# A change to a kernel

A Trainium2 kernel in raw Bass. Each change is traced through the code before it is run; then its result is given, and at the end why.

## The inputs

From the reference program:

~~~python
kernel_name = 'mk_gnn_preln_d4_gnn_r32_2ae8ce'
~~~

The reference program's inputs, by name, type and shape:

~~~text
x: float32 [3125, 128]
src: int32 [53125]
dst: int32 [53125]
edge_weight: float32 [53125]
L0_gnn_W: float32 [128, 128]
L0_gnn_b: float32 [128]
L1_gnn_fw1: float32 [5, 32, 128]
L1_gnn_fb1: float32 [5, 128]
L1_gnn_fw2: float32 [5, 128, 128]
L1_gnn_fb2: float32 [5, 128]
L1_gnn_lin1_w: float32 [5, 128, 128]
L1_gnn_lin2_w: float32 [5, 128, 128]
L1_gnn_lin2_b: float32 [5, 128]
L1_gnn_ln_g: float32 [5, 128]
L1_gnn_ln_b: float32 [5, 128]
L2_gnn_gate_w: float32 [1, 256]
L2_gnn_gate_b: float32 [1]
L3_gnn_W: float32 [128, 128]
L3_gnn_b: float32 [128]
~~~

## The kernel

This version passes the check below. Parts that the changes do not touch are left out, as marked.

~~~python
from contextlib import ExitStack
import math
import concourse.bass as bass
from concourse import mybir
F32 = mybir.dt.float32
I32 = mybir.dt.int32
ALU = mybir.AluOpType
ACT = mybir.ActivationFunctionType
AX = mybir.AxisListType.X
P = 128
N_NODES = 3125
N_EDGES = 53125
D = 128
DEPTH = 5
RADIAL = 32
CUTOFF = 5.0
EPS = 1e-5
LN2 = math.log(2.0)
CH = 8
GROUP = CH * P
Q = 4
GROUPS = -(-N_EDGES // GROUP)
TURNS = GROUPS // Q
assert GROUPS == TURNS * Q
LAST = N_EDGES - (GROUPS - 1) * GROUP
LAST_P, LAST_J = LAST // CH, LAST % CH
WIN = 80
TILES = -(-N_NODES // P)
BT = 5
BATCHES = TILES // BT
assert TILES == BATCHES * BT
BN = BT * P
NPAD = TILES * P
TAIL = N_NODES - (TILES - 1) * P
MAX_PASSES = -(-N_NODES // WIN)
POOL_MEANS = (3, 4)
POOL_BATCHES = (1, 3)
ROW2 = D + 4
def build(nc, a, out):
    ctx = ExitStack()
    with ctx:
        def sb(name, shape, dt=F32):
            return ctx.enter_context(nc.sbuf_tensor(name, shape, dt))
        def pb(name):
            return ctx.enter_context(nc.psum_tensor(name, [P, 2 * 512], F32))
        def sem(name):
            return ctx.enter_context(nc.semaphore(name))
        table = nc.dram_tensor("table", [NPAD, D], F32, kind="Internal").ap()
        table2 = nc.dram_tensor("table2", [NPAD, ROW2], F32, kind="Internal").ap()
        ident = sb("ident", [P, P])
        ones = sb("ones", [P, P])
        neg_ln2 = sb("neg_ln2", [P, P])
        one_dth = sb("one_dth", [P, P])
        win_i = sb("win_i", [P, WIN], I32)
        win = sb("win", [P, WIN])
        pass_i = sb("pass_i", [P, MAX_PASSES], I32)
        pass_at = sb("pass_at", [P, MAX_PASSES])
        offset_i = sb("offset_i", [P, 1], I32)
        neg_offset = sb("neg_offset", [P, 1])
        src_i = sb("src_i", [P, (GROUPS + Q) * CH], I32)
        dst_i = sb("dst_i", [P, GROUPS * CH], I32)
        w_e = sb("w_e", [P, GROUPS * CH])
        c_e = sb("c_e", [P, GROUPS * CH])
        c_t = sb("c_t", [P, GROUPS * CH])
        turns_i = sb("turns_i", [P, GROUPS * CH], I32)
        dst0 = sb("dst0", [P, GROUPS * CH])
        dst_rel = sb("dst_rel", [P, GROUPS * CH])
        least = sb("least", [GROUPS, 1])
        most = sb("most", [GROUPS, 1])
        least_b = sb("least_b", [GROUPS, P])
        span_b = sb("span_b", [GROUPS, P])
        base0 = sb("base0", [P, GROUPS])
        base_f = sb("base_f", [P, GROUPS])
        base_i = sb("base_i", [P, GROUPS], I32)
        span_max = sb("span_max", [P, 1])
        pass_hit = sb("pass_hit", [P, MAX_PASSES])
        passes_f = sb("passes_f", [P, 1])
        passes_i = sb("passes_i", [P, 1], I32)
        basis = sb("basis", [P, TURNS * GROUP])
        staged_src = sb("staged_src", [P, Q, CH], I32)
        rows = sb("rows", [P, Q, CH, ROW2])
        table_rows = rows[:, :, :, :].rearrange("p q j w -> p (q j) w")
        onehot = sb("onehot", [P, CH, WIN])
        scatter = sb("scatter", [P, CH, WIN])
        gate = sb("gate", [P, CH, WIN])
        work = sb("work", [P, 4, 2, 512])
        slog = work[:, 0, :, :]
        hidden = work[:, 1, :, :]
        filt = work[:, 2, :, :]
        msg = work[:, 3, :, :]
        node_work = work[:, :, :, :].rearrange("p a h e -> p (a h e)")
        pos = sb("pos", [P, NPAD])
        x = sb("x", [P, TILES, D])
        y = sb("y", [P, TILES, D])
        agg = sb("agg", [P, NPAD + WIN])
        deg = sb("deg", [P, NPAD + WIN])
        dst_row = agg[0:GROUPS, 0:GROUP].bitcast(I32)
        score = basis[:, 0:NPAD + WIN]
        deg_col = sb("deg_col", [P, TILES])
        dcol = sb("dcol", [P, TILES])
# ... lines 101 to 120 left out
        lin1 = sb("lin1", [P, DEPTH, D])
        lin2 = sb("lin2", [P, DEPTH, D])
        lb2 = sb("lb2", [P, DEPTH, D])
        ln_g = sb("ln_g", [P, DEPTH, D])
        ln_b = sb("ln_b", [P, DEPTH, D])
        ln_gT = sb("ln_gT", [P, DEPTH])
        ln_bT = sb("ln_bT", [P, DEPTH])
        row_b = sb("row_b", [P, DEPTH, D])
        row_b_l = sb("row_b_l", [P, D])
        gate_w = sb("gate_w", [P, 2])
        gate_wb = sb("gate_wb", [P, P])
        gate_b = sb("gate_b", [P, 1])
        fb1_ln2, lnb_wide, glin = (pos[:, n * DEPTH * D:(n + 1) * DEPTH * D].rearrange("p (l d) -> p l d", d=D)
                                   for n in range(3))
        pA, pB, pC, pD = pb("pA"), pb("pB"), pb("pC"), pb("pD")
        turned_ps = (pA, pB)
        rows_ps = (pC, pD)
        edges_loaded = sem("edges_loaded")
        x_loaded = [sem(f"x_loaded{b}") for b in range(BATCHES)]
        x_pad_set = sem("x_pad_set")
        loaded = sem("loaded")
        pads_set = sem("pads_set")
        pool_own = sem("pool_own")
        consts_made = sem("consts_made")
        dve_own = sem("dve_own")
        act_own = sem("act_own")
        spans_spread = sem("spans_spread")
        windows_ps = sem("windows_ps")
        w_turned = sem("w_turned")
        w_taken = sem("w_taken")
        sums_ps = sem("sums_ps")
# ... lines 152 to 155 left out
        gathers = [sem(f"gathers{q}") for q in range(Q)]
        gathered = [sem(f"gathered{q}") for q in range(Q)]
        staged = [sem(f"staged{q}") for q in range(Q)]
        first_dma = sem("first_dma")
        table_dma = sem("table_dma")
        table_ready = sem("table_ready")
        scatter_full = sem("scatter_full")
        sum_full = sem("sum_full")
        sum_free = sem("sum_free")
        gate_in = sem("gate_in")
        gate_full = sem("gate_full")
        filter_ready = sem("filter_ready")
# ... lines 168 to 202 left out
        stored = sem("stored")
        def per_chunk(tile, at):
            return tile[:, bass.ds(at, CH)].unsqueeze(2).broadcast_to([P, CH, WIN])
        def over_chunks(row):
            return row.unsqueeze(1).broadcast_to([P, CH, WIN])
        def over_tiles(row, n=BT):
            return row.unsqueeze(1).broadcast_to([P, n, D])
        def per_tile(col):
            return col.unsqueeze(2).broadcast_to([P, BT, D])
        def tiles(tile, b):
            return tile[:, b * BT:(b + 1) * BT, :]
        def as_tiles(ps):
            return ps[:, 0:BN].rearrange("p (k d) -> p k d", d=D)
        def nodes(b):
            return slice(b * BN, (b + 1) * BN)
        def tile_nodes(b, k):
            return slice((b * BT + k) * P, (b * BT + k + 1) * P)
        def table_part(tab, b):
            return tab[b * BN:(b + 1) * BN, :].rearrange("(t p) d -> p t d", p=P)
        def own_of(eng, done):
            def own(ins):
                ins.then_inc(done, 1)
                eng.wait_ge(done, 1)
                eng.sem_inc(done, -1)
            return own
        def statistics(dve, state, b):
            own = own_of(dve, dve_own)
            for t in range(b * BT, (b + 1) * BT):
                ins = dve.bn_stats(stats[:, t, :], state[:, t, :])
            own(ins)
            for t in range(b * BT, (b + 1) * BT):
                ins = dve.bn_aggr(mv[:, t, :], stats[:, t, :])
            return ins
        def inverse_root(dve, root, arg):
            own = own_of(dve, dve_own)
            dve.sem_inc(var_full, 1)
            dve.wait_ge(guess_full, 1)
            dve.sem_inc(guess_full, -1)
            tmp = newton[:, :]
            own(dve.scalar_tensor_tensor(tmp, root, -0.5, root, ALU.mult, ALU.mult))
            own(dve.tensor_tensor(tmp, tmp, arg, ALU.mult))
            own(dve.scalar_tensor_tensor(root, tmp, 1.5, root, ALU.add, ALU.mult))
        def deviations(dve):
            own_of(dve, dve_own)(dve.tensor_scalar(var[:, :], mv[:, :, 1], EPS, None, ALU.add))
            inverse_root(dve, rstd[:, :], var[:, :])
        def guess_root(act, root, arg):
            own = own_of(act, act_own)
            act.wait_ge(var_full, 1)
            act.sem_inc(var_full, -1)
            own(act.activation(root, arg, ACT.Ln))
            act.activation(root, root, ACT.Exp, scale=-0.5).then_inc(guess_full, 1)
        def centring_ready(dve, b):
            own = own_of(dve, dve_own)
            own(dve.tensor_scalar(neg_mean[:, b * BT:(b + 1) * BT], mv[:, b * BT:(b + 1) * BT, 0], -1.0, None, ALU.mult))
            dve.sem_inc(centre_in, 1)
        def centre_relu(act, dst, b, done):
            act.wait_ge(centre_in, 1)
            act.sem_inc(centre_in, -1)
            for k in range(BT):
                t = b * BT + k
                ins = act.activation(tiles(dst, b)[:, k, 0:D], x[:, t, :], ACT.Relu, bias=neg_mean[:, t:t + 1])
            ins.then_inc(done, 1)
        def scaled_table(dve):
            for b in range(BATCHES):
                part = tiles(table_rows, b)[:, :, 0:D]
                dve.wait_ge(centred, 1)
                dve.sem_inc(centred, -1)
                dve.tensor_tensor(part, part, per_tile(rstd[:, b * BT:(b + 1) * BT]), ALU.mult).then_inc(tab_full, 1)
        def write_table(act, tab, width, b):
            act.dma_start(table_part(tab, b), tiles(table_rows, b)[:, :, 0:width]).then_inc(table_dma, 16)
        def table_written(act):
            act.wait_ge(table_dma, 16 * BATCHES)
            act.sem_inc(table_dma, -16 * BATCHES)
            act.sem_inc(table_ready, 1)
        def written_by_vector(act, tab, width):
            for b in range(BATCHES):
                act.wait_ge(tab_full, 1)
                act.sem_inc(tab_full, -1)
                write_table(act, tab, width, b)
            table_written(act)
        with nc.Block() as block:
            @block.sync
            def _(sp):
                def load(dst, src, done=edges_loaded):
                    sp.dma_start(dst, src).then_inc(done, 16)
                full = (GROUPS - 1) * GROUP
                sp.wait_ge(pads_set, 1)
                def edges(dst, src):
                    load(dst[:, 0:(GROUPS - 1) * CH].rearrange("p (g j) -> p g j", j=CH),
                         src[0:full].rearrange("(g p j) -> p g j", p=P, j=CH))
                    load(dst[0:LAST_P, (GROUPS - 1) * CH:GROUPS * CH],
                         src[full:full + LAST_P * CH].rearrange("(p j) -> p j", j=CH))
                    load(dst[LAST_P:LAST_P + 1, (GROUPS - 1) * CH:(GROUPS - 1) * CH + LAST_J],
                         src[full + LAST_P * CH:N_EDGES].rearrange("(a j) -> a j", a=1))
# ... lines 297 to 303 left out
                load(src_i[:, GROUPS * CH:(GROUPS + Q) * CH].rearrange("p (g j) -> p g j", j=CH),
                     a["src"][0:Q * GROUP].rearrange("(g p j) -> p g j", p=P, j=CH))
                def load_weight(dst, src, turned=False):
                    sp.dma_start(dst, src, allow_slow_non_contiguous=turned).then_inc(loaded, 16)
                load_weight(w0[:, :], a["L0_gnn_W"])
                load_weight(w3[:, :], a["L3_gnn_W"])
# ... lines 310 to 323 left out
            N_EDGE_LOADS = 3 + 9 + 1
            N_LOADS = 4 + Q + 4 + 4 + 4
# ... lines 326 to 340 left out
            def _(pool):
                pool.memset(ident[:, :], 0.0).then_inc(pool_own, 1)
                pool.iota(win_i[:, :], pattern=[[1, WIN]], base=0, channel_multiplier=0)
                pool.iota(pass_i[:, :], pattern=[[WIN, MAX_PASSES]], base=0, channel_multiplier=0)
                pool.iota(offset_i[:, :], pattern=[[0, 1]], base=0, channel_multiplier=1)
                pool.wait_ge(pool_own, 1)
                pool.sem_inc(pool_own, -1)
                pool.affine_select(out=ident[:, :], in_=ident[:, :], compare_op=ALU.not_equal, fill=1.0,
                                   base=0, pattern=[[-1, P]], channel_multiplier=1).then_inc(consts_made, 1)
            @block.tensor
            def _(pe):
                pe.wait_ge(spans_spread, 1)
                pe.wait_ge(consts_made, 1)
                pe.matmul(pA[:, 0:GROUPS], least_b[:, :], ident[0:GROUPS, 0:GROUPS], start=True, stop=True)
                pe.matmul(pB[:, 0:GROUPS], span_b[:, :], ident[0:GROUPS, 0:GROUPS], start=True, stop=True)\
                  .then_inc(windows_ps, 1)
            @block.vector
            def _(dve):
                own = own_of(dve, dve_own)
                dve.memset(x[:, TILES - 1, :], 0.0).then_inc(x_pad_set, 1)
                dve.memset(src_i[:, :], 0)
                dve.memset(dst_i[:, :], -1)
                dve.memset(w_e[:, :], 0.0).then_inc(pads_set, 1)
                dve.memset(ones[:, :], 1.0)
                dve.memset(neg_ln2[:, :], -LN2)
                dve.memset(one_dth[:, :], 1.0 / D)
                dve.memset(fw1_q[:, :, :], 0.0)
                dve.memset(basis[(Q - 1) * RADIAL:P, (TURNS - 1) * GROUP + LAST:TURNS * GROUP], 0.0)
                dve.memset(deg[:, :], 0.0)
                dve.memset(rows[:, :, :, D:ROW2], 0.0)
                dve.wait_ge(consts_made, 1)
                dve.tensor_copy(win[:, :], win_i[:, :])
                dve.tensor_copy(pass_at[:, :], pass_i[:, :])
                own(dve.tensor_scalar(offset_i[:, :], offset_i[:, :], RADIAL - 1, None, ALU.bitwise_and))
                dve.tensor_scalar(neg_offset[:, :], offset_i[:, :], -CUTOFF / (RADIAL - 1), None, ALU.mult)
                for b in range(BATCHES):
                    dve.wait_ge(x_loaded[b], 16 if b < BATCHES - 1 else 32)
                    own(statistics(dve, x, b))
                    centring_ready(dve, b)
                deviations(dve)
# ... lines 381 to 386 left out
                own(dve.tensor_tensor(most[:, :], most[:, :], least[:, :], ALU.subtract))
                dve.tensor_copy(least_b[:, :], least[:, 0:1].broadcast_to([GROUPS, P]))
                dve.tensor_copy(span_b[:, :], most[:, 0:1].broadcast_to([GROUPS, P])).then_inc(spans_spread, 1)
                dve.tensor_copy(dst0[:, :], dst_i[:, :])
                dve.wait_ge(windows_ps, 1)
# ... lines 392 to 398 left out
        with nc.Block() as block:
# ... lines 400 to 415 left out
            def _(pool):
# ... lines 417 to 431 left out
                def means():
                    pool.wait_ge(agg_whole, 1)
                    pool.sem_inc(agg_whole, -1)
                    for b in POOL_MEANS:
                        pool.tensor_tensor(pos[:, nodes(b)], agg[:, nodes(b)], deg[:, nodes(b)], ALU.mult).then_inc(mean_full, 1)
                gather(table, D)
                with pool.Fori(0, DEPTH - 1):
                    gather(table, D)
                    means()
                    for b in POOL_BATCHES:
                        pool.wait_ge(scaled, 1)
                        pool.sem_inc(scaled, -1)
                        part = tiles(table_rows, b)[:, :, 0:D]
                        pool.tensor_tensor(part, part, over_tiles(row_b_l[:, :]), ALU.add).then_inc(tab_full_pool, 1)
                gather(table, D)
                means()
# ... lines 448 to 450 left out
            def _(pe):
                n_pass = pe.value_load(passes_i[0:1, 0:1], min_val=1, max_val=MAX_PASSES)
                def prepare_weights():
                    pe.wait_ge(loaded, 16 * N_LOADS)
                    pe.transpose(pA[:, 0:P], w0[:, :], ident[:, :])
                    pe.transpose(pB[:, 0:P], w3[:, :], ident[:, :]).then_inc(w_turned, 1)
                    pe.wait_ge(w_taken, 1)
                    pe.sem_inc(w_taken, -1)
                    for l in range(DEPTH):
                        pe.matmul(pA[:, l * D:(l + 1) * D], fb1_ln2[:, l, :], fw2[:, l, :], start=True, stop=True)
                        last = pe.matmul(pB[:, l * D:(l + 1) * D], neg_ln2[:, :], lin2[:, l, :], start=True, stop=True)
                    last.then_inc(sums_ps, 1)
                    pe.wait_ge(fold_in, 1)
                    pe.sem_inc(fold_in, -1)
                    for l in range(1, DEPTH):
                        pe.matmul(pA[:, l * D:(l + 1) * D], lnb_wide[:, l, :], lin1[:, l, :], start=True, stop=True)
                        last = pe.matmul(pB[:, l * D:(l + 1) * D], one_dth[:, :], glin[:, l, :], start=True, stop=True)
                    last.then_inc(fold_ps, 1)
                def plain_edges(degrees=False):
                    with pe.Fori(0, n_pass):
                        with pe.Fori(0, TURNS):
                            for q in range(Q):
                                pe.wait_ge(scatter_full, 1)
                                pe.sem_inc(scatter_full, -1)
                                pe.wait_ge(sum_free, 1)
                                pe.sem_inc(sum_free, -1)
                                if degrees:
                                    for j in range(CH):
                                        pe.matmul(pD[:, 0:WIN], ones[:, :], onehot[:, j, :],
                                                  start=(j == 0), stop=(j == CH - 1))
                                for j in range(CH):
                                    mm = pe.matmul(pC[:, 0:WIN], rows[:, q, j, 0:D], scatter[:, j, :],
                                                   start=(j == 0), stop=(j == CH - 1))
                                mm.then_inc(sum_full, 1)
                def hidden_units(i, q, h):
                    pe.matmul(pA[:, h * 512:(h + 1) * 512], fw1_q[:, q, :],
                              basis[:, bass.ds(i * GROUP + h, 512, 2)], start=True, stop=True).then_inc(hid_full[h], 1)
                def conv_turn(l, i, last):
                    for q in range(Q):
                        for h in range(2):
                            pe.wait_ge(ssp_full[h], 1)
                            pe.sem_inc(ssp_full[h], -1)
                            for c in range(CH // 2):
                                mm = pe.matmul(pB[:, h * 512 + c * D:h * 512 + (c + 1) * D],
                                               hidden[:, h, c:512:CH // 2], fw2[:, l, :], start=True, stop=True)
                            mm.then_inc(filt_full[h], 1)
                            if q < Q - 1:
                                hidden_units(i, q + 1, h)
                            elif not last:
                                hidden_units(i + 1, 0, h)
                        pe.wait_ge(scatter_full, 1)
                        pe.sem_inc(scatter_full, -1)
                        pe.wait_ge(sum_free, 1)
                        pe.sem_inc(sum_free, -1)
                        for h in range(2):
                            pe.wait_ge(msg_full[h], 1)
                            pe.sem_inc(msg_full[h], -1)
                            for c in range(CH // 2):
                                mm = pe.matmul(pC[:, 0:WIN], msg[:, h, c * D:(c + 1) * D], scatter[:, 2 * c + h, :],
                                               start=(h == 0 and c == 0), stop=(h == 1 and c == CH // 2 - 1))
                        mm.then_inc(sum_full, 1)
                def conv_edges(l):
                    pe.wait_ge(filter_ready, 1)
                    pe.sem_inc(filter_ready, -1)
                    with pe.Fori(0, n_pass):
                        for h in range(2):
                            hidden_units(0, 0, h)
                        with pe.Fori(0, TURNS - 1) as i:
                            conv_turn(l, i, last=False)
                        conv_turn(l, TURNS - 1, last=True)
                def linear(weights, ready=None):
                    for b in range(BATCHES):
                        if ready is not None:
                            pe.wait_ge(ready, 1)
                            pe.sem_inc(ready, -1)
# ... lines 526 to 529 left out
                        for k in range(BT):
                            to, at = ps[:, k * D:(k + 1) * D], agg[:, tile_nodes(b, k)]
                            mm = pe.transpose(to, at, ident[:, :]) if weights is None else \
                                pe.matmul(to, at, weights, start=True, stop=True)
                        mm.then_inc(lin_full, 1)
                def linear_and_rows(weights, ready, row_weights):
                    for s in range(BATCHES + 2):
                        if s < BATCHES:
                            if ready is not None:
                                pe.wait_ge(ready, 1)
                                pe.sem_inc(ready, -1)
# ... lines 541 to 543 left out
                            for k in range(BT):
                                mm = pe.matmul(turned_ps[s % 2][:, k * D:(k + 1) * D], agg[:, tile_nodes(s, k)], weights,
                                               start=True, stop=True)
                            mm.then_inc(lin_full, 1)
                        if s >= 2:
                            pe.wait_ge(yT_full, 1)
                            pe.sem_inc(yT_full, -1)
                        if 1 <= s <= BATCHES:
                            pe.wait_ge(y_full, 1)
                            pe.sem_inc(y_full, -1)
                            for k in range(BT):
                                mm = pe.transpose(pC[:, k * P:(k + 1) * P], y[:, (s - 1) * BT + k, :], ident[:, :])
                            mm.then_inc(yT_ps, 1)
                        if s >= 2:
                            if s >= 3:
                                pe.wait_ge(rows_free, 1)
                                pe.sem_inc(rows_free, -1)
                            for k in range(BT):
                                mm = pe.matmul(pD[:, k * D:(k + 1) * D], node_work[:, tile_nodes(s - 2, k)], row_weights,
                                               start=True, stop=True)
                            mm.then_inc(rows_full, 1)
                    pe.wait_ge(lin_free, 2)
                    pe.sem_inc(lin_free, -2)
                    pe.wait_ge(rows_free, 1)
                    pe.sem_inc(rows_free, -1)
                def through_turned(use):
                    for b in range(BATCHES + 1):
                        if b < BATCHES:
                            pe.wait_ge(y_full, 1)
                            pe.sem_inc(y_full, -1)
                            for k in range(BT):
                                mm = pe.transpose(turned_ps[b % 2][:, k * P:(k + 1) * P], y[:, b * BT + k, :], ident[:, :])
                            mm.then_inc(yT_ps, 1)
                        if b >= 1:
                            pe.wait_ge(yT_full, 1)
                            pe.sem_inc(yT_full, -1)
                            use(b - 1)
# ... lines 581 to 584 left out
                for t in range(TILES):
                    mm = pe.matmul(pD[:, t:t + 1], deg[0:1, t * P:(t + 1) * P], ones[0:1, 0:1], start=True, stop=True)
                mm.then_inc(deg_ps, 1)
                linear_and_rows(w0T[:, :], None, lin1[:, 0, :])
                with pe.Fori(0, DEPTH - 1) as l:
# ... lines 590 to 595 left out
                def scores(b):
                    if b >= 2:
                        pe.wait_ge(rows_free, 1)
                        pe.sem_inc(rows_free, -1)
                    yT = node_work[:, nodes(b)]
                    ps = rows_ps[b % 2]
                    pe.matmul(ps[:, 0:512], gate_wb[:, :], yT[:, 0:512], start=True, stop=True)
                    pe.matmul(ps[:, 512:BN], gate_wb[:, :], yT[:, 512:BN], start=True, stop=True)
                    for k in range(BT):
                        mm = pe.matmul(ps[:, BN + k:BN + k + 1], yT[:, k * P:(k + 1) * P], gate_w[:, 1:2],
                                       start=True, stop=True)
                    mm.then_inc(col_full, 1)
                through_turned(scores)
                pe.wait_ge(rows_free, 2)
# ... lines 610 to 619 left out
            def _(act):
                n_pass = act.value_load(passes_i[0:1, 0:1], min_val=1, max_val=MAX_PASSES)
                def own(ins):
                    ins.then_inc(act_own, 1)
                    act.wait_ge(act_own, 1)
                    act.sem_inc(act_own, -1)
                def basis_of_edges():
# ... lines 627 to 637 left out
                    act.sem_inc(angle_full, -1)
                    act.activation(c_t[:, :], c_e[:, :], ACT.Sin, scale=math.pi / (2 * CUTOFF)).then_inc(sine_full, 1)
                    act.preload_act_table_set("natural_log_exp_and_others")
                    act.wait_ge(basis_w, 16 * (Q + 1))
                    own(act.activation(basis[:, :], basis[:, :], ACT.Square, bias=neg_offset[:, 0:1]))
                    step = CUTOFF / (RADIAL - 1)
                    own(act.activation(basis[:, :], basis[:, :], ACT.Exp, scale=-0.5 / (step * step)))
                def softplus_log(dst, arg, full, **bias):
                    own(act.activation(dst, arg, ACT.Abs, **bias))
                    own(act.activation(dst, dst, ACT.Exp, scale=-1.0))
                    act.activation(dst, dst, ACT.Ln, bias=1.0).then_inc(full, 1)
                def turned(b, ps):
                    act.wait_ge(yT_ps, 1)
                    act.sem_inc(yT_ps, -1)
                    act.activation(node_work[:, nodes(b)], ps[:, 0:BN], ACT.Copy).then_inc(yT_full, 1)
# ... lines 653 to 693 left out
                def conv_edges():
                    act.wait_ge(bias_ready, 1)
                    act.sem_inc(bias_ready, -1)
                    with act.Fori(0, n_pass):
                        with act.Fori(0, TURNS):
                            for q in range(Q):
                                for h in range(2):
                                    act.wait_ge(hid_full[h], 1)
                                    act.sem_inc(hid_full[h], -1)
                                    softplus_log(slog[:, h, :], pA[:, h * 512:(h + 1) * 512], slog_full[h],
                                                 bias=fb1_l[:, 0:1])
# ... lines 705 to 728 left out
                for b in range(BATCHES + 1):
                    if b < BATCHES:
                        turned(b, turned_ps[b % 2])
                    if b >= 1:
                        act.wait_ge(tab_full, 1)
                        act.sem_inc(tab_full, -1)
                        own(act.activation(score[:, nodes(b - 1)], rows_ps[(b - 1) % 2][:, 0:BN], ACT.Copy))
                        act.sem_inc(rows_free, 1)
                        write_table(act, table2, ROW2, b - 1)
                table_written(act)
                with act.Fori(0, n_pass):
                    with act.Fori(0, TURNS):
                        for q in range(Q):
                            act.wait_ge(gate_in, 1)
                            act.sem_inc(gate_in, -1)
                            act.activation(gate[:, :, :], gate[:, :, :], ACT.Tanh).then_inc(gate_full, 1)
                act.preload_act_table_set("natural_log_exp_and_others")
                for b in range(BATCHES):
                    centre_relu(act, table_rows, b, centred)
                guess_root(act, rstd[:, :], var[:, :])
                written_by_vector(act, table, D)
            @block.vector
            def _(dve):
                n_pass = dve.value_load(passes_i[0:1, 0:1], min_val=1, max_val=MAX_PASSES)
                def own(ins):
                    ins.then_inc(dve_own, 1)
                    dve.wait_ge(dve_own, 1)
                    dve.sem_inc(dve_own, -1)
                for q in range(Q):
                    dve.sem_inc(staged[q], 1)
                dve.sem_inc(sum_free, 1)
                def prepare_weights():
                    own(dve.tensor_scalar(turns_i[:, :], w_e[:, :], 1.0 / (2 * CUTOFF), None, ALU.mult))
                    own(dve.scalar_tensor_tensor(c_e[:, :], turns_i[:, :], -2 * CUTOFF, w_e[:, :], ALU.mult, ALU.add))
                    dve.sem_inc(angle_full, 1)
                    dve.wait_ge(loaded, 16 * N_LOADS)
                    dve.tensor_scalar(nfb1[:, :], fb1[:, :], -1.0, None, ALU.mult)
                    dve.tensor_scalar(fb1_ln2[:, :, :], fb1[:, :].unsqueeze(2).broadcast_to([P, DEPTH, P]), -LN2, None,
                                      ALU.add)
                    dve.tensor_copy(gate_wb[:, :], gate_w[:, 0:1].broadcast_to([P, P]))
                    dve.wait_ge(w_turned, 1)
                    dve.sem_inc(w_turned, -1)
                    dve.tensor_copy(w0T[:, :], pA[:, 0:P])
                    dve.tensor_copy(w3T[:, :], pB[:, 0:P]).then_inc(w_taken, 1)
                    dve.wait_ge(sine_full, 1)
                    dve.sem_inc(sine_full, -1)
                    own(dve.tensor_tensor(c_t[:, :], c_t[:, :], c_t[:, :], ALU.mult))
                    own(dve.tensor_scalar(c_t[:, :], c_t[:, :], -1.0, 1.0, ALU.mult, ALU.add))
                    own(dve.tensor_scalar(c_e[:, :], w_e[:, :], CUTOFF, None, ALU.is_lt))
                    dve.tensor_tensor(c_e[:, :], c_e[:, :], c_t[:, :], ALU.mult)
                    dve.wait_ge(sums_ps, 1)
                    dve.sem_inc(sums_ps, -1)
                    for bias, ps in ((fb2, pA), (lb2, pB)):
                        flat = bias[:, :, :].rearrange("p l d -> p (l d)")
                        ins = dve.tensor_tensor(flat, flat, ps[:, 0:DEPTH * D], ALU.add)
                    own(ins)
                    for l in range(1, DEPTH):
                        dve.tensor_scalar(glin[:, l, :], lin1[:, l, :], ln_gT[:, l - 1:l], None, ALU.mult)
                    own(dve.tensor_copy(lnb_wide[:, 1:DEPTH, :],
                                        ln_bT[:, 0:DEPTH - 1].unsqueeze(2).broadcast_to([P, DEPTH - 1, P])))
                    dve.sem_inc(fold_in, 1)
                    dve.wait_ge(fold_ps, 1)
                    dve.sem_inc(fold_ps, -1)
                    def flat(tile, first, end):
                        return tile[:, first:end, :].rearrange("p l d -> p (l d)")
                    dve.tensor_copy(flat(row_b, 1, DEPTH), pA[:, D:DEPTH * D])
                    dve.tensor_tensor(flat(lin1, 1, DEPTH), flat(glin, 1, DEPTH), pB[:, D:DEPTH * D], ALU.subtract)
                    own(dve.tensor_tensor(flat(lb2, 1, DEPTH), flat(lb2, 1, DEPTH), flat(ln_b, 0, DEPTH - 1), ALU.add))
                def start_sums():
                    dve.memset(agg[:, :], 0.0)
                    dve.tensor_copy(dst_rel[:, :], dst0[:, :])
                    dve.tensor_copy(base_f[:, :], base0[:, :])
                    own(dve.tensor_copy(base_i[:, :], base0[:, :]))
                def next_pass():
                    dve.tensor_scalar(dst_rel[:, :], dst_rel[:, :], -float(WIN), None, ALU.add)
                    own(dve.tensor_scalar(base_f[:, :], base_f[:, :], float(WIN), float(NPAD), ALU.add, ALU.min))
                    own(dve.tensor_copy(base_i[:, :], base_f[:, :]))
                def window_start(i, q):
                    return dve.value_load(base_i[0:1, bass.ds(i * Q + q, 1)], min_val=0, max_val=NPAD)
                def match(dst, at):
                    return dve.tensor_tensor(dst[:, :, :], over_chunks(win[:, :]), per_chunk(dst_rel, at), ALU.is_equal)
                def add_sums(i, q, base, degrees=False):
                    dve.wait_ge(sum_full, 1)
                    dve.sem_inc(sum_full, -1)
                    dve.tensor_copy(staged_src[:, q, :], src_i[:, bass.ds(i * (Q * CH) + (Q + q) * CH, CH)])\
                       .then_inc(staged[q], 1)
                    if degrees:
                        own(dve.tensor_tensor(deg[:, bass.ds(base, WIN)], deg[:, bass.ds(base, WIN)], pD[:, 0:WIN], ALU.add))
                    dve.tensor_tensor(agg[:, bass.ds(base, WIN)], agg[:, bass.ds(base, WIN)], pC[:, 0:WIN], ALU.add)\
                       .then_inc(sum_free, 1)
                def last_sum():
                    dve.wait_ge(sum_free, 1)
                def plain_edges(kind):
                    with dve.Fori(0, n_pass):
                        with dve.Fori(0, TURNS) as i:
                            for q in range(Q):
                                at = i * (Q * CH) + q * CH
                                base = window_start(i, q)
                                dve.wait_ge(gathered[q], 1)
                                dve.sem_inc(gathered[q], -1)
                                if kind == "count":
                                    match(scatter, at).then_inc(scatter_full, 1)
                                elif kind == "weight":
                                    own(match(onehot, at))
                                    dve.tensor_tensor(scatter[:, :, :], onehot[:, :, :], per_chunk(w_e, at), ALU.mult)\
                                       .then_inc(scatter_full, 1)
                                else:
                                    dve.tensor_tensor(gate[:, :, :], over_chunks(score[:, bass.ds(base, WIN)]),
                                                      rows[:, q, :, D:D + 1].broadcast_to([P, CH, WIN]), ALU.add)\
                                       .then_inc(gate_in, 1)
                                    own(match(onehot, at))
                                    own(dve.tensor_tensor(onehot[:, :, :], onehot[:, :, :], per_chunk(w_e, at), ALU.mult))
                                    dve.wait_ge(gate_full, 1)
                                    dve.sem_inc(gate_full, -1)
                                    dve.tensor_tensor(scatter[:, :, :], onehot[:, :, :], gate[:, :, :], ALU.mult)\
                                       .then_inc(scatter_full, 1)
                                add_sums(i, q, base, degrees=(kind == "weight"))
                        next_pass()
                    last_sum()
                def softplus_rest(h):
                    dve.wait_ge(slog_full[h], 1)
                    dve.sem_inc(slog_full[h], -1)
                    dve.scalar_tensor_tensor(hidden[:, h, :], pA[:, h * 512:(h + 1) * 512], nfb1_l[:, 0:1],
                                             slog[:, h, :], ALU.max, ALU.add).then_inc(ssp_full[h], 1)
                def conv_turn(l, i, last):
                    for q in range(Q):
                        at = i * (Q * CH) + q * CH
                        base = window_start(i, q)
                        own(match(onehot, at))
                        dve.tensor_tensor(scatter[:, :, :], onehot[:, :, :], per_chunk(c_e, at), ALU.mult)\
                           .then_inc(scatter_full, 1)
                        for h in range(2):
                            dve.wait_ge(filt_full[h], 1)
                            dve.sem_inc(filt_full[h], -1)
                            f4 = filt[:, h, :].rearrange("p (c d) -> p c d", d=D)
                            own(dve.tensor_tensor(
                                f4, pB[:, h * 512:(h + 1) * 512].rearrange("p (c d) -> p c d", d=D),
                                over_tiles(fb2[:, l, :], CH // 2), ALU.add))
                            if h == 0:
                                dve.wait_ge(gathered[q], 1)
                                dve.sem_inc(gathered[q], -1)
                            dve.tensor_tensor(msg[:, h, :].rearrange("p (c d) -> p c d", d=D), f4,
                                              rows[:, q, h:CH:2, 0:D], ALU.mult).then_inc(msg_full[h], 1)
                        if not (last and q == Q - 1):
                            for h in range(2):
                                softplus_rest(h)
                        add_sums(i, q, base)
                def conv_edges(l, last):
                    for q in range(Q):
                        dve.tensor_copy(fw1_q[q * RADIAL:(q + 1) * RADIAL, q, :], fw1[q * RADIAL:(q + 1) * RADIAL, l, :])
                    dve.tensor_copy(nfb1_l[:, :], nfb1[:, bass.ds(l, 1)]).then_inc(filter_ready, 1)
                    own(dve.tensor_copy(fb1_l[:, :], fb1[:, bass.ds(l, 1)]))
                    dve.sem_inc(bias_ready, 1)
                    start_sums()
                    if not last:
                        dve.wait_ge(gathered[0], 1)
                        own(dve.tensor_copy(row_b_l[:, :], row_b[:, l + 1, :]))
                    with dve.Fori(0, n_pass):
                        for h in range(2):
                            softplus_rest(h)
                        with dve.Fori(0, TURNS - 1) as i:
                            conv_turn(l, i, last=False)
                        conv_turn(l, TURNS - 1, last=True)
                        next_pass()
                    last_sum()
                def over_nodes(tile):
                    return tile[:, :].unsqueeze(2).broadcast_to([P, TILES, D])
# ... lines 896 to 912 left out
                for b in range(BATCHES):
                    dve.wait_ge(raw_full, 1)
                    dve.sem_inc(raw_full, -1)
                    part = tiles(table_rows, b)[:, :, 0:D]
                    dve.tensor_tensor(part, part, per_tile(rstd[:, b * BT:(b + 1) * BT]), ALU.mult).then_inc(tab_full, 1)
                own(dve.tensor_tensor(y[:, :, :], y[:, :, :], over_nodes(rstd), ALU.mult))
                own(dve.tensor_tensor(y[:, :, :], y[:, :, :], over_tiles(lb2[:, 0, :], TILES), ALU.add))
                own(dve.tensor_scalar(deg[:, :], deg[:, :], 1.0, None, ALU.max))
                own(dve.reciprocal(deg[:, :], deg[:, :]))
                def conv_layer(l, last):
                    conv_edges(l, last)
                    dve.sem_inc(agg_whole, 1)
                    def absolute(b):
                        if b in POOL_MEANS:
                            dve.wait_ge(mean_full, 1)
                            dve.sem_inc(mean_full, -1)
                        else:
                            own(dve.tensor_tensor(pos[:, nodes(b)], agg[:, nodes(b)], deg[:, nodes(b)], ALU.mult))
                        dve.scalar_tensor_tensor(node_work[:, nodes(b)], pos[:, nodes(b)], -1.0, pos[:, nodes(b)],
                                                 ALU.mult, ALU.max).then_inc(abs_full, 1)
                    def aggregate(b):
                        dve.wait_ge(stats_made, 1)
                        dve.sem_inc(stats_made, -1)
                        for t in range(b * BT, (b + 1) * BT):
                            ins = dve.bn_aggr(mv[:, t, :], stats[:, t, :])
                        return ins
                    absolute(0)
                    absolute(1)
                    for s in range(BATCHES + 1):
                        if s + 2 < BATCHES:
                            absolute(s + 2)
                        if s < BATCHES:
                            dve.wait_ge(log_full, 1)
                            dve.sem_inc(log_full, -1)
                            dve.scalar_tensor_tensor(agg[:, nodes(s)], pos[:, nodes(s)], 0.0, node_work[:, nodes(s)],
                                                     ALU.max, ALU.add).then_inc(v_full, 1)
                        if s >= 1:
                            b = s - 1
# ... lines 951 to 1003 left out
                for b in range(BATCHES):
# ... lines 1005 to 1008 left out
                    dve.tensor_scalar(part[:, :, D:D + 1], rows_ps[b % 2][:, BN:BN + BT].unsqueeze(2), gate_b[:, 0:1], None,
                                      ALU.add).then_inc(tab_full, 1)
                start_sums()
                plain_edges("gate")
# ... lines 1013 to 1034 left out
_INS = ['x', 'src', 'dst', 'edge_weight', 'L0_gnn_W', 'L0_gnn_b', 'L1_gnn_fw1', 'L1_gnn_fb1', 'L1_gnn_fw2',
        'L1_gnn_fb2', 'L1_gnn_lin1_w', 'L1_gnn_lin2_w', 'L1_gnn_lin2_b', 'L1_gnn_ln_g', 'L1_gnn_ln_b',
        'L2_gnn_gate_w', 'L2_gnn_gate_b', 'L3_gnn_W', 'L3_gnn_b']
def kernel(**inputs):
# ... lines 1039 to 1043 left out
    for name in _INS:
        arr = np.ascontiguousarray(inputs[name])
        arrays[f"in_{name}_dram"] = arr
        args[name] = nc.dram_tensor(f"in_{name}_dram", arr.shape, mybir.dt.from_np(arr.dtype),
                                    kind="ExternalInput").ap()
    out = nc.dram_tensor("out_0_dram", (N_NODES, D), F32, kind="ExternalOutput").ap()
# ... lines 1050 to 1053 left out
~~~

## The check

Each version is built for the chip and then run in the instruction-level simulator with its race detector on. The run must end, and the outputs must be finite and agree with the reference within bounds. A version can fail by a data race, a semaphore race, a deadlock, NaN or inf, wrong values, a read of memory that it has not written, or a refusal by the build. The simulator fills memory that was never written with NaN and refuses most reads of bytes that still belong to an earlier tile. The race detector takes semaphore waits and drains, with what follows from them, as order. Queue order serves between TensorE's matmuls and transposes, except in the row-tile case below; on another engine it does not order a compute instruction's write after an earlier compute instruction's read, whatever the distance. It also counts as data races, when nothing orders them, two engines on one PSUM bank and 32-partition quadrant, reads included; two matmuls from different row tiles of one tiling mode into one bank and quadrant; and two Pool instructions in which different Q7 cores both read or both write the same 16 partitions, the cores being counted from each operand's start partition. A wait on an engine's compute instruction covers its earlier compute instructions. Most reads of SBUF or PSUM bytes last written under another tensor's name are refused, padding included.

## Change 1, to the kernel above

~~~diff
--- before.py
+++ after.py
@@ -4,6 +4,7 @@
 from concourse import mybir
 F32 = mybir.dt.float32
 I32 = mybir.dt.int32
+BF16 = mybir.dt.bfloat16
 ALU = mybir.AluOpType
 ACT = mybir.ActivationFunctionType
 AX = mybir.AxisListType.X
@@ -49,6 +50,7 @@
         table2 = nc.dram_tensor("table2", [NPAD, ROW2], F32, kind="Internal").ap()
         ident = sb("ident", [P, P])
         ones = sb("ones", [P, P])
+        ones_bf = sb("ones_bf", [P, P], BF16)
         neg_ln2 = sb("neg_ln2", [P, P])
         one_dth = sb("one_dth", [P, P])
         win_i = sb("win_i", [P, WIN], I32)
@@ -80,8 +82,8 @@
         staged_src = sb("staged_src", [P, Q, CH], I32)
         rows = sb("rows", [P, Q, CH, ROW2])
         table_rows = rows[:, :, :, :].rearrange("p q j w -> p (q j) w")
-        onehot = sb("onehot", [P, CH, WIN])
-        scatter = sb("scatter", [P, CH, WIN])
+        onehot = sb("onehot", [P, 2, CH, WIN], BF16)
+        scatter = sb("scatter", [P, 2, CH, WIN])
         gate = sb("gate", [P, CH, WIN])
         work = sb("work", [P, 4, 2, 512])
         slog = work[:, 0, :, :]
@@ -133,6 +135,8 @@
         fb1_ln2, lnb_wide, glin = (pos[:, n * DEPTH * D:(n + 1) * DEPTH * D].rearrange("p (l d) -> p l d", d=D)
                                    for n in range(3))
         pA, pB, pC, pD = pb("pA"), pb("pB"), pb("pC"), pb("pD")
+        sum_ps = (pC[:, 0:WIN], pC[:, 512:512 + WIN])
+        deg_sum_ps = (pD[:, 0:WIN], pD[:, 512:512 + WIN])
         turned_ps = (pA, pB)
         rows_ps = (pC, pD)
         edges_loaded = sem("edges_loaded")
@@ -362,6 +366,7 @@
                 dve.memset(dst_i[:, :], -1)
                 dve.memset(w_e[:, :], 0.0).then_inc(pads_set, 1)
                 dve.memset(ones[:, :], 1.0)
+                dve.memset(ones_bf[:, :], 1.0)
                 dve.memset(neg_ln2[:, :], -LN2)
                 dve.memset(one_dth[:, :], 1.0 / D)
                 dve.memset(fw1_q[:, :, :], 0.0)
@@ -476,10 +481,10 @@
                                 pe.sem_inc(sum_free, -1)
                                 if degrees:
                                     for j in range(CH):
-                                        pe.matmul(pD[:, 0:WIN], ones[:, :], onehot[:, j, :],
+                                        pe.matmul(deg_sum_ps[q % 2], ones_bf[:, :], onehot[:, q % 2, j, :],
                                                   start=(j == 0), stop=(j == CH - 1))
                                 for j in range(CH):
-                                    mm = pe.matmul(pC[:, 0:WIN], rows[:, q, j, 0:D], scatter[:, j, :],
+                                    mm = pe.matmul(sum_ps[q % 2], rows[:, q, j, 0:D], scatter[:, q % 2, j, :],
                                                    start=(j == 0), stop=(j == CH - 1))
                                 mm.then_inc(sum_full, 1)
                 def hidden_units(i, q, h):
@@ -506,7 +511,7 @@
                             pe.wait_ge(msg_full[h], 1)
                             pe.sem_inc(msg_full[h], -1)
                             for c in range(CH // 2):
-                                mm = pe.matmul(pC[:, 0:WIN], msg[:, h, c * D:(c + 1) * D], scatter[:, 2 * c + h, :],
+                                mm = pe.matmul(sum_ps[q % 2], msg[:, h, c * D:(c + 1) * D], scatter[:, q % 2, 2 * c + h, :],
                                                start=(h == 0 and c == 0), stop=(h == 1 and c == CH // 2 - 1))
                         mm.then_inc(sum_full, 1)
                 def conv_edges(l):
@@ -756,7 +761,7 @@
                     dve.sem_inc(dve_own, -1)
                 for q in range(Q):
                     dve.sem_inc(staged[q], 1)
-                dve.sem_inc(sum_free, 1)
+                dve.sem_inc(sum_free, 2)
                 def prepare_weights():
                     own(dve.tensor_scalar(turns_i[:, :], w_e[:, :], 1.0 / (2 * CUTOFF), None, ALU.mult))
                     own(dve.scalar_tensor_tensor(c_e[:, :], turns_i[:, :], -2 * CUTOFF, w_e[:, :], ALU.mult, ALU.add))
@@ -806,43 +811,57 @@
                 def window_start(i, q):
                     return dve.value_load(base_i[0:1, bass.ds(i * Q + q, 1)], min_val=0, max_val=NPAD)
                 def match(dst, at):
-                    return dve.tensor_tensor(dst[:, :, :], over_chunks(win[:, :]), per_chunk(dst_rel, at), ALU.is_equal)
+                    return dve.tensor_tensor(dst, over_chunks(win[:, :]), per_chunk(dst_rel, at), ALU.is_equal)
                 def add_sums(i, q, base, degrees=False):
                     dve.wait_ge(sum_full, 1)
                     dve.sem_inc(sum_full, -1)
                     dve.tensor_copy(staged_src[:, q, :], src_i[:, bass.ds(i * (Q * CH) + (Q + q) * CH, CH)])\
                        .then_inc(staged[q], 1)
                     if degrees:
-                        own(dve.tensor_tensor(deg[:, bass.ds(base, WIN)], deg[:, bass.ds(base, WIN)], pD[:, 0:WIN], ALU.add))
-                    dve.tensor_tensor(agg[:, bass.ds(base, WIN)], agg[:, bass.ds(base, WIN)], pC[:, 0:WIN], ALU.add)\
+                        own(dve.tensor_tensor(deg[:, bass.ds(base, WIN)], deg[:, bass.ds(base, WIN)], deg_sum_ps[q % 2], ALU.add))
+                    dve.tensor_tensor(agg[:, bass.ds(base, WIN)], agg[:, bass.ds(base, WIN)], sum_ps[q % 2], ALU.add)\
                        .then_inc(sum_free, 1)
                 def last_sum():
-                    dve.wait_ge(sum_free, 1)
+                    dve.wait_ge(sum_free, 2)
                 def plain_edges(kind):
+                    def begin(i, q):
+                        at = i * (Q * CH) + q * CH
+                        pair, factors = onehot[:, q % 2, :, :], per_chunk(w_e, at)
+                        dve.wait_ge(gathered[q], 1)
+                        dve.sem_inc(gathered[q], -1)
+                        if kind == "count":
+                            match(scatter[:, q % 2, :, :], at).then_inc(scatter_full, 1)
+                        elif kind == "weight":
+                            own(match(pair, at))
+                            dve.tensor_tensor(scatter[:, q % 2, :, :], pair, factors, ALU.mult).then_inc(scatter_full, 1)
+                        else:
+                            dve.tensor_tensor(gate[:, :, :], over_chunks(score[:, bass.ds(window_start(i, q), WIN)]),
+                                              rows[:, q, :, D:D + 1].broadcast_to([P, CH, WIN]), ALU.add)\
+                               .then_inc(gate_in, 1)
+                            own(match(pair, at))
+                            own(dve.tensor_tensor(scatter[:, q % 2, :, :], pair, factors, ALU.mult))
+                    def finish(q):
+                        if kind == "gate":
+                            dve.wait_ge(gate_full, 1)
+                            dve.sem_inc(gate_full, -1)
+                            part = scatter[:, q % 2, :, :]
+                            own(dve.tensor_tensor(part, part, gate[:, :, :], ALU.mult))
+                            dve.sem_inc(scatter_full, 1)
+                    def turn(i, last):
+                        for q in range(Q):
+                            if q < Q - 1:
+                                begin(i, q + 1)
+                            elif not last:
+                                begin(i + 1, 0)
+                            add_sums(i, q, window_start(i, q), degrees=(kind == "weight"))
+                            if not (last and q == Q - 1):
+                                finish((q + 1) % Q)
                     with dve.Fori(0, n_pass):
-                        with dve.Fori(0, TURNS) as i:
-                            for q in range(Q):
-                                at = i * (Q * CH) + q * CH
-                                base = window_start(i, q)
-                                dve.wait_ge(gathered[q], 1)
-                                dve.sem_inc(gathered[q], -1)
-                                if kind == "count":
-                                    match(scatter, at).then_inc(scatter_full, 1)
-                                elif kind == "weight":
-                                    own(match(onehot, at))
-                                    dve.tensor_tensor(scatter[:, :, :], onehot[:, :, :], per_chunk(w_e, at), ALU.mult)\
-                                       .then_inc(scatter_full, 1)
-                                else:
-                                    dve.tensor_tensor(gate[:, :, :], over_chunks(score[:, bass.ds(base, WIN)]),
-                                                      rows[:, q, :, D:D + 1].broadcast_to([P, CH, WIN]), ALU.add)\
-                                       .then_inc(gate_in, 1)
-                                    own(match(onehot, at))
-                                    own(dve.tensor_tensor(onehot[:, :, :], onehot[:, :, :], per_chunk(w_e, at), ALU.mult))
-                                    dve.wait_ge(gate_full, 1)
-                                    dve.sem_inc(gate_full, -1)
-                                    dve.tensor_tensor(scatter[:, :, :], onehot[:, :, :], gate[:, :, :], ALU.mult)\
-                                       .then_inc(scatter_full, 1)
-                                add_sums(i, q, base, degrees=(kind == "weight"))
+                        begin(0, 0)
+                        finish(0)
+                        with dve.Fori(0, TURNS - 1) as i:
+                            turn(i, last=False)
+                        turn(TURNS - 1, last=True)
                         next_pass()
                     last_sum()
                 def softplus_rest(h):
@@ -854,8 +873,8 @@
                     for q in range(Q):
                         at = i * (Q * CH) + q * CH
                         base = window_start(i, q)
-                        own(match(onehot, at))
-                        dve.tensor_tensor(scatter[:, :, :], onehot[:, :, :], per_chunk(c_e, at), ALU.mult)\
+                        own(match(onehot[:, q % 2, :, :], at))
+                        dve.tensor_tensor(scatter[:, q % 2, :, :], onehot[:, q % 2, :, :], per_chunk(c_e, at), ALU.mult)\
                            .then_inc(scatter_full, 1)
                         for h in range(2):
                             dve.wait_ge(filt_full[h], 1)
~~~

### Trace

1. Hunks in order.
- `BF16` is named.
- `ones_bf` [P, P] bf16 is added (256 bytes per partition).
- `onehot` becomes [P, 2, CH, WIN] bf16 (still 2560 bytes); `scatter` becomes [P, 2, CH, WIN] fp32 (2560 to 5120 bytes).
- `sum_ps` and `deg_sum_ps` name two halves of pC and pD, columns 0 and 512, which are two banks of each.
- A memset fills `ones_bf`.
- PE `plain_edges` and `conv_turn` index the slot by `q % 2`.
- `sum_free` starts at 2 instead of 1.
- `match` takes an AP; `add_sums` reads `sum_ps[q % 2]`; `last_sum` waits for 2.
- DVE `plain_edges` is rebuilt as `begin`, `finish` and `turn`, one group ahead.
- DVE `conv_turn` uses the slots.

2. Operands. `ones_bf` is written by DVE in the first block, before any use. The degree matmul takes bf16 on both sides with fp32 output in PSUM, 80 columns, inside one bank. The 0/1 values of `onehot` are exact in bf16, and its products with fp32 factors go into fp32 `scatter`. Both are ordinary VectorE elementwise instructions on SBUF, where bf16 writes are legal.

3. Space. The growth is 256 + 2560 = 2816 bytes per partition. The total cannot be formed, because lines 101 to 120 hold tiles that are not shown.

4. Indices. GROUPS = 52, TURNS = 13. `turn(i, last=False)` runs for i = 0..11 and its last `begin` is `begin(i + 1, 0)`; for i = 11 that is turn 12, column 384 of 416. `turn(12, last=True)` begins only q = 1, 2, 3. Each pass therefore begins, adds and finishes 52 groups, the same as PE. The expression `i + 1` already appears in PE's `hidden_units(i + 1, 0, h)`.

5. Is a PSUM slot overwritten before it is read? Number the groups k. PE's wait before group k needs 2 + adds − k ≥ 1, so adds ≥ k − 1: adds 0..k−2 have completed. Group k shares its bank with group k−2, already added. Q is even, so the parity continues over turns and passes. The other slot is in another bank, so DVE reading one while PE writes the other is no bank conflict. The degree add on pD is owned before the agg add that raises `sum_free`, so the same wait protects it.

6. Is a `scatter` or `onehot` slot overwritten while PE still reads it? `begin` of group k+1 writes slot (k+1) % 2, last read by group k−1. Just before it comes `add_sums` of k−1, with `dve.wait_ge(sum_full, 1)`. In "weight" and "count" the counter can reach 2, but PE increments arrive in order, and the j-th decrement consumes the j-th sum. That wait closes both the PE read and DVE's own multiply, which PE had waited for through `scatter_full`.

7. Can it deadlock? Trip 0: `begin(0,0)` raises `scatter_full`, PE computes group 0; `begin(0,1)` needs `gathered[1]`, granted by the initial `staged[1]`. At q = 3, `begin(i+1, 0)` needs `gathered[0]`, whose `staged[0]` was raised in `add_sums(i, 0)` three groups earlier. In gate mode ACT's tanh runs between `begin` and `finish`, and DVE waits for `gate_full` only in `finish`. No cycle is visible; the body of `gather` is left out.

8. Gate tile. `begin` writes `gate` after `finish` of the previous group owned its multiply. The in-place tanh is bracketed by `gate_in` and `gate_full`. The score read and the `rows` column read are covered by the following `own(match(...))`, before `staged` allows another gather into those rows.

9. `last_sum`. PE's final decrement precedes the last `sum_full`, which DVE has waited for. After it the value is 2 minus the adds still in flight, so 2 means that both have landed. It is not passed early.

10. Are two consecutive agg adds ordered? Both do `agg[window] = agg[window] + sum`. In the old code, with `sum_free` starting at 1, group k+1 could not start until add k had raised `sum_free`, and `sum_full` brought that back to DVE. With 2 credits, `sum_full` of k+1 implies only adds up to k−1 (step 5). So another link from add k to add k+1 is needed, kind by kind.

11. Conv. Between adds stand `own(match(...))` and the filter's own; a wait on a later DVE instruction covers the earlier add. Closed.

12. "weight". `begin` of k+2 contains `own(match(pair, at))` after add k. On the last trip, where no `begin` follows, `own` on the deg add precedes the agg add. For deg itself the same own stands between. "gate" has an own in `finish` after every add but the last, and `last_sum` follows the last one. Both close.

13. "count". The lines after add k are: `finish`, which does nothing; `begin` of k+2, which waits `gathered` and issues `match(scatter[:, q % 2, :, :], at).then_inc(scatter_full, 1)` with no own; then `add_sums` of k+1, which waits `sum_full`, copies into `staged_src`, and adds.
- `gathered` for k+2 hangs on a staging copy that comes before add k.
- `sum_full` of k+1 comes from PE after `scatter_full` of k+1, raised before add k.
- `scatter_full` of k+2, which would cover add k, is waited for by PE only in group k+2, after it has raised `sum_full` of k+1.
- The last trip, q = 2 to q = 3, lacks even the intervening match.
Nothing orders add k's read and write of agg before add k+1's write.

14. Do the windows overlap? A group holds 1024 edges and the mean degree is 53125 / 3125 = 17, so with edges ordered by destination a group advances about 60 nodes under an 80-wide window: neighbours share columns. Bases clamped at NPAD in later passes coincide too. The check says queue order on an engine other than TensorE does not order a write after an earlier read, whatever the distance. The Trainium skill's VectorE page says the DRAIN between Vector instructions is no visibility fence.

15. Is "count" executed? Its call would be in lines left out (896 to 912 or 1013 to 1034). "gate" is called in print; "weight" is the only kind that fills deg; the branch "count" is kept and carefully rebuilt by the change, so a layer very probably runs it, most plausibly the L3 one.

16. Weighing. Buffers, banks, credits and the other two kinds close. The one open place is the unordered read-modify-write of `agg` in the count pass, once `sum_free` no longer chains the adds. It would be met on overlapping windows, ahead of any wrong value. The forecast is a data race; what remains for a pass is that no hidden line runs the count kind.

Verdict before the run: it fails with a data race (chance of passing: 23 in 100).

### Result

The version failed with a data race.

~~~text
RaceCondition: Single-core race (core 0)
READ(agg) without proper synchronization with prior op WRITE(agg) which is DVE instruction #4071, but this READ is only synchronized with DVE instructions through #4069.
Prior Instruction I-5802 : DVE TensorTensor out=[dt.float32@agg_set:R[DVE_tmp_5805][[3280, 128], [1, 80]]] in=[dt.float32@agg_set:R[DVE_tmp_5805][[3280, 128], [1, 80]], dt.float32@pC_set:[[1024, 128], [1, 80]]] op=AluOpType.add  update:S[sum_free]++1
Current Instruction I-5840 : DVE TensorTensor out=[dt.float32@agg_set:R[DVE_tmp_5843][[3280, 128], [1, 80]]] in=[dt.float32@agg_set:R[DVE_tmp_5843][[3280, 128], [1, 80]], dt.float32@pC_set+512:[[1024, 128], [1, 80]]] op=AluOpType.add  update:S[sum_free]++1
~~~

## Trying a fix

Step 13 found it. Add #4071 (slot 0 of `pC`) writes `agg`; the next add (`pC_set+512`) is covered only through #4069, the preceding `match`, #4070 being the staging copy. The repair must complete each add before the next; owning it covers the last trip too.

~~~diff
--- before.py
+++ after.py
@@ -820,6 +820,6 @@
                     if degrees:
                         own(dve.tensor_tensor(deg[:, bass.ds(base, WIN)], deg[:, bass.ds(base, WIN)], deg_sum_ps[q % 2], ALU.add))
-                    dve.tensor_tensor(agg[:, bass.ds(base, WIN)], agg[:, bass.ds(base, WIN)], sum_ps[q % 2], ALU.add)\
-                       .then_inc(sum_free, 1)
+                    own(dve.tensor_tensor(agg[:, bass.ds(base, WIN)], agg[:, bass.ds(base, WIN)], sum_ps[q % 2], ALU.add))
+                    dve.sem_inc(sum_free, 1)
                 def last_sum():
                     dve.wait_ge(sum_free, 2)
~~~

`own` waits for every add before a later one can be issued, in all kinds and on the last trip, and `sum_free` rises once per add as before. Two credits and both slots remain, and `last_sum` still sees 2. No tile grows. The remaining risk is a later fault hidden by this one, such as the order of the first two `scatter_full` increments in the count pass; a pass is likely. Chance of passing: 88 in 100.

The patched version passed the check.

The run confirms that owning each `agg` add removes the race; it was not run on a chip. This cures the fault and keeps both slots, both credits and the one-group lead. It gives up DVE issuing past an unfinished add, in the other kinds and conv as well, where order already stood. The call with "count" is in left-out lines, but every other printed pass has an `own` between its `agg` adds, so the message fits only "count". No other printed place needs mending.

## Why change 1 failed

The check's text decides: it takes semaphore waits and drains as order. With one credit, PE waited for the previous add's `sum_free` before the next group, which protected the adds; `dve.sem_inc(sum_free, 2)` breaks that chain. On a chip it is unclear: the Trainium skill's VectorE page measures stale same-engine reads without a semaphore, but one intervening DVE op removed them, and the `staged_src` copy always intervenes.

The trace in hindsight. The forecast was right, and steps 10 and 13 decided it. Step 15 rested on left-out lines, guessing that "count" is called; step 14 assumed edges ordered by destination to make windows overlap. The result settles that some consecutive windows overlap and, by that exclusion, that "count" is called. Step 7 says without limit that `begin(0,0)` raises `scatter_full`; that holds for "weight" and "count", while in "gate" `finish(0)` raises it. The message names the later add's read after the earlier add's write; step 13 names only the later add's write, but the missing order is the same. The patched version passed, so no second fault showed.

To carry over. When a credit semaphore is raised above 1, list everything the single credit ordered, including the consumer's own successive read-modify-writes of an accumulator, and check each branch for another wait between them.
